# A change to a kernel

A Trainium2 kernel in raw Bass. Each change is traced through the code before it is run; then its result is given, and at the end why.

## The inputs

From the reference program:

~~~python
kernel_name = 'mk_early_fusion_d1_tok_img256_r4_c5a8d3'
~~~

The reference program's inputs, by name, type and shape:

~~~text
x: float32 [4, 64, 128, 64]
txt: float32 [4, 128, 64]
L0_tok_W: float32 [64, 1152]
L0_attn_W_in: float32 [128, 64]
L0_attn_conv_w: float32 [64, 1, 4]
L0_attn_conv_b: float32 [64]
L0_attn_W_bc: float32 [128, 64]
L0_attn_b_bc: float32 [128]
L0_attn_W_lam: float32 [64, 64]
L0_attn_b_lam: float32 [64]
L0_attn_A: float32 [64, 64]
L0_attn_W_out: float32 [64, 64]
L0_ffn_Wq_pk: float32 [64, 512]
L0_ffn_pk_keys: float32 [2, 64, 8, 32]
L0_ffn_Wq: float32 [64, 512]
L0_ffn_keys_table: float32 [32768, 64]
L0_ffn_values_table: float32 [32768, 64]
L0_ffn_Wo: float32 [512, 64]
~~~

## The kernel

This version passes the check below. Parts that the changes do not touch are left out, as marked.

~~~python
from contextlib import ExitStack
import numpy as np
import concourse.bass as bass
from concourse import mybir
F32 = mybir.dt.float32
U32 = mybir.dt.uint32
ALU = mybir.AluOpType
ACT = mybir.ActivationFunctionType
AX = mybir.AxisListType
P = 128
BATCH, CHANNELS, TIME, VARS = 4, 64, 128, 64
PATCH, STRIDE = 16, 8
PATCHES = TIME // STRIDE
FREQS = PATCH // 2 + 1
DIM = 64
TEXT = 128
TOKENS = VARS * PATCHES
LEN = TOKENS + TEXT
TILES = LEN // P
STATE = 64
TAPS = 4
PAIRS = STATE // 2
CHUNKS = 3
CH = LEN // CHUNKS
UNITS = CHUNKS * PAIRS
LAG = 4
HEADS = 8
KEYS = 64
TOP = 16
FOLDED = TOP // 2
KEYDIM = 32
ROW = 2 * DIM
LIMITS = [TOP // (a + 1) for a in range(TOP)]
PLACES = [sum(LIMITS[:a]) for a in range(TOP)]
CANDS = sum(LIMITS)
LOWEST = float(np.finfo(np.float32).min)
MASKED = -1e30
LN_EPS = 1e-5
DECAY_EPS = 1e-6
NORMS = [("in", 0), ("in", 1), ("out", 0), ("in", 2), ("out", 1), ("out", 2)]
PICKS = 4
CREDIT = 2
RANK_STEPS = 25
TICKS = ((5, 5, 4, 4), (5, 5, 4, 0), (4, 4, 4, 4), (4, 4, 4, 4), (0, 0, 0, 0),
         (0, 4, 4, 4), (4, 4, 4, 3), (3, 3, 3, 0), (0, 0, 0, 0))
FOLLOWING = {
# ... lines 47 to 54 left out
def attended(t, s):
    if s:
        return t, s - 1
    return (t - 1, HEADS // 2 - 1) if t else None
def stages(kind):
# ... lines 60 to 79 left out
    for t in range(TILES):
        for s in range(HEADS // 2):
# ... lines 82 to 88 left out
            for stage in FOLLOWING.get((t, s), ()):
                if ahead or stage[0] == "out" and stage[1]:
                    yield stage
        if ahead or t + 2 < TILES:
            yield "sim", t + 2, 0
    yield "step", TILES - 1, (HEADS // 2, range(0))
    yield "finish", TILES - 1, 0
    yield "close", TILES - 1, 0
def wide_steps(kind):
    out = ["weff", "wcomb"] if kind == "first" else []
    for name, a, s in stages(kind):
        if name == "tok":
            out += [("tok", a)]
        elif name == "front":
            out += [("in", a, ("mean", "var", "proj", "gates")[s])]
        elif name == "out" and s:
            out += [("out", a, ("mean", "var")[s - 1])]
        elif name == "sim":
            out += [("sim", a)]
        elif name == "step" and attended(a, s[0]):
            t, pair = attended(a, s[0])
            out += [(what, t, h) for h in (2 * pair, 2 * pair + 1) for what in ("score", "turned")]
    return out
def small_steps(kind, filled):
    out = []
    for name, a, s in stages(kind):
        if name == "query":
            out += [("q", a), ("res", a)]
        elif name == "out" and s == 0:
            out += [("out", a)]
        elif name == "step" and s[0] < HEADS // 2:
            s = s[0]
            out += [] if filled else [("kv", a, 2 * s), ("kv", a, 2 * s + 1)]
            out += [("keys", a, s)]
    return out
class Count:
    def __init__(self, sem, lists):
        self.sem = sem
        self.at = {kind: {key: i for i, key in enumerate(steps)} for kind, steps in lists.items()}
        self.first, self.turn = len(lists["first"]), len(lists["turn"])
    def before(self, kind, b, key):
        i = self.at[kind][key]
        return i if kind == "first" else b * self.turn + (self.first + i)
    def after(self, kind, b, key):
        i = self.at[kind][key] + 1 if key else 0
        return i if kind == "first" else b * self.turn + (self.first + i)
def program(nc, x, text, text_t, w_tok, dft, w_in, conv_w, conv_b, w_bc, b_bc, w_lam, b_lam, decay, w_out,
            w_qpk, keys, w_q, tables, w_o, ident_d, fold_d, causal_d, out):
    kinds = ("first", "turn", "last")
    with ExitStack() as ctx:
        def sb(name, shape, dt=F32):
            return ctx.enter_context(nc.sbuf_tensor(name, shape, dt))
        def ps(name, shape):
            return ctx.enter_context(nc.psum_tensor(name, shape, F32))
        def sem(name):
            return ctx.enter_context(nc.semaphore(name))
# ... lines 145 to 188 left out
        def ring(first, n):
            return [arena[:, (first + i) * CH:(first + i + 1) * CH] for i in range(n)]
# ... lines 191 to 193 left out
        sims = sb("sims", [P, 2 * HEADS, KEYS])
        top_v = sb("top_v", [P, 2 * HEADS, TOP])
        top_i = sb("top_i", [P, 2 * HEADS, TOP], U32)
        idx1 = sb("idx1", [P, HEADS, TOP])
        cand = sb("cand", [P, HEADS, CANDS])
        cand_i = sb("cand_i", [P, HEADS, CANDS])
        best = sb("best", [P, HEADS, TOP])
        best_at = sb("best_at", [P, HEADS, TOP], U32)
        hot = sb("hot", [P, 2, TOP, CANDS])
        row_f = sb("row_f", [P, HEADS, TOP])
        expo = sb("expo", [P, HEADS, TOP])
        zsum = sb("zsum", [P, HEADS])
        zinv = sb("zinv", [P, HEADS])
        row_i = sb("row_i", [P, 3, HEADS * TOP], U32)
        weight = sb("weight", [P, 3, HEADS, TOP])
        rows = sb("rows", [P, HEADS, TOP, ROW])
        vals = sb("vals", [P, TILES, HEADS, DIM])
        k_nat = sb("k_nat", [P, 2, DIM])
# ... lines 212 to 221 left out
        out_s = sb("out_s", [P, DIM])
        rows_flat = rows[:].rearrange("p h j r -> p (h j r)")
        w18 = rows_flat[0:2 * FREQS, 0:DIM * CHANNELS].rearrange("r (o c) -> r o c", o=DIM)
        wqpk_s = rows_flat[0:KEYDIM, 4096:5120].rearrange("d (g i) -> d g i", i=DIM)
# ... lines 226 to 235 left out
        wide_drained = Count(sem("wide_drained"), {k: wide_steps(k) for k in kinds})
        small_filled = Count(sem("small_filled"), {k: small_steps(k, True) for k in kinds})
        small_drained = Count(sem("small_drained"), {k: small_steps(k, False) for k in kinds})
        squared = sem("squared")
        log_ready = sem("log_ready")
        inv_ready = sem("inv_ready")
        newton = sem("newton")
        normed = sem("normed")
        convolved = sem("convolved")
        u_copied = sem("u_copied")
        sig_exp = sem("sig_exp")
        sig_step = sem("sig_step")
        lam_ready = sem("lam_ready")
        lam2_ready = sem("lam2_ready")
        z_log = sem("z_log")
        picked = sem("picked")
        z_ready = sem("z_ready")
        b_ready = sem("b_ready")
        c_ready = sem("c_ready")
        bu_ready = sem("bu_ready")
        scaled = sem("scaled")
        scanned = sem("scanned")
        carried = sem("carried")
        cy_ready = sem("cy_ready")
        y_summed = sem("y_summed")
        gated = sem("gated")
        h1_copied = sem("h1_copied")
        rank_step = sem("rank_step")
        shifted = sem("shifted")
        expo_ready = sem("expo_ready")
        row_i_ready = sem("row_i_ready")
        weight_ready = sem("weight_ready")
        gathered = [sem(f"gathered{h}") for h in range(HEADS)]
        weighted = sem("weighted")
        halved = sem("halved")
        rows_summed = [sem(f"rows_summed{h}") for h in range(HEADS)]
        max_ready = sem("max_ready")
        o_filled = sem("o_filled")
        o_inv = sem("o_inv")
        o_normed = sem("o_normed")
        o_turned = sem("o_turned")
        o_t_ready = sem("o_t_ready")
        fin_filled = sem("fin_filled")
        out_ready = sem("out_ready")
        stored = sem("stored")
        loads = [
            (ident[:], ident_d), (fold[:], fold_d), (causal[:], causal_d), (dft_s[:], dft),
            (w18, w_tok), (wqpk_s, w_qpk), (keys_s, keys),
            (win[:, 0, :], w_in[:, 0:DIM]), (win[:, 1, :], w_in[:, DIM:]), (win[:, 2, :], w_in[:, DIM:]),
            (cw[0:DIM, :], conv_w), (cw[DIM:P, :], conv_w), (cb[0:DIM, :], conv_b), (cb[DIM:P, :], conv_b),
            (wbc[:], w_bc), (bbc[:], b_bc), (wlam[:, 0, :], w_lam), (wlam[:, 1, :], w_lam),
            (blam[0:DIM, :], b_lam), (blam[DIM:P, :], b_lam), (wout, w_out), (raw_a, decay),
            (wq[:], w_q), (wo[:], w_o),
        ]
        def ring_free(eng, s, value):
            if not isinstance(value, int) or value > 0:
                eng.wait_ge(s, value)
        def plain(eng):
            eng.sem_inc(passed, 1)
        def norm_of(i, where, c):
            return len(NORMS) * i + NORMS.index((where, c))
        def cols_of(c):
            return slice(c * CH, (c + 1) * CH)
        def tick_batch(b, v):
            return (b, v) if v < UNITS + LAG else (b + 1, v - UNITS - LAG)
        block = ctx.enter_context(nc.Block())
        @block.sync
        def _(sync):
            for dst, src in loads:
                sync.dma_start(dst, src).then_inc(weights_in, 16)
            def load_half(kind, b, i, half):
# ... lines 307 to 317 left out
                else:
                    last = 64 - STRIDE
                    sync.dma_start(x2[CHANNELS:P, 0:last, :],
                                   x[i, :, lo + STRIDE:TIME, :]).then_inc(x_in[1], 16)
                    sync.dma_start(x2[CHANNELS:P, last:64, :],
                                   x[i, :, TIME - 1:TIME, :].broadcast_to([CHANNELS, STRIDE, VARS])
                                   ).then_inc(x_in[1], 16)
            def store(b, t):
                sync.wait_ge(out_ready, TILES * b + t + 1 + CREDIT)
                sync.dma_start(out[b, t * P:(t + 1) * P, :], out_s[:]).then_inc(stored, 16)
# ... lines 328 to 339 left out
        def _(pool):
# ... lines 341 to 345 left out
            def gather(b):
                for t in range(TILES):
                    g = TILES * b + t
                    pool.wait_ge(row_i_ready, g + 1)
                    for h in range(HEADS):
                        pool.wait_ge(rows_summed[h], g + CREDIT)
                        plain(pool)
                        for j in range(TOP):
                            at = h * TOP + j
                            nc.gpsimd.indirect_dma_start(
                                rows[:, h, j, :], None, tables,
                                bass.IndirectOffsetOnAxis(ap=row_i[:, t % 3, at:at + 1], axis=0),
                            ).then_inc(gathered[h], 16)
            with pool.Fori(0, BATCH - 1) as b:
                gather(b)
            gather(BATCH - 1)
        @block.scalar
        def _(act):
            nc.scalar.preload_act_table_set(EXP_AND_LN)
            act.wait_ge(weights_in, 16 * len(loads))
            act.wait_ge(wide_filled.sem, wide_filled.after("first", 0, "weff"))
            nc.scalar.copy(w_eff[:].rearrange("p k o -> p (k o)"), wide_flat[:, 0:512]).then_inc(wide_drained.sem, 1)
            act.wait_ge(wide_filled.sem, wide_filled.after("first", 0, "wcomb"))
            nc.scalar.copy(wcomb[:], wide_flat[0:DIM, 0:1024]).then_inc(wide_drained.sem, 1)
            act.wait_ge(set_up, 2)
            nc.scalar.activation(sp[1], sp[0], ACT.Exp).then_inc(spread, 1)
            act.wait_ge(set_up, SETUP_STEPS)
            def full(kind, b, key):
                act.wait_ge(wide_filled.sem, wide_filled.after(kind, b, key))
            def inverse_root(kind, b, i, where, c):
                n = norm_of(i, where, c)
                full(kind, b, (where, c, "var"))
                nc.scalar.activation(sq, wide[0:DIM, 0, 0:CH], ACT.Ln, bias=ln_eps[0:DIM, :]).then_inc(log_ready, 1)
                act.wait_ge(log_ready, n + 1)
                nc.scalar.activation(sq, sq, ACT.Exp, scale=-0.5).then_inc(inv_ready, 1)
            def tok(kind, b, i, half):
                full(kind, b, ("tok", half))
                if half == 0:
                    ring_free(act, h1_copied, CHUNKS * i)
                dst = h_t[:, 0:TOKENS].rearrange("o (v n) -> o n v", n=PATCHES)[:, 8 * half:8 * half + 8, :]
                src = wide[0:DIM, 0, :].rearrange("o (n v) -> o n v", v=VARS)
                nc.scalar.copy(dst, src).then_inc(wide_drained.sem, 1)
# ... lines 388 to 402 left out
            def tick(i, u):
                if u >= UNITS:
                    return
                c, p = divmod(u, PAIRS)
                done = UNITS * i + u
                s = sig[:, c * CH:(c + 1) * CH]
                if p == 0:
                    act.wait_ge(sig_step, 2 * (CHUNKS * i + c) + 2)
                ring_free(act, c_ready, done - PICKS + 1)
                nc.scalar.copy(pick[u % PICKS][:], fold[:, 2 * p:2 * p + 2].unsqueeze(2).broadcast_to([P, 2, DIM])
                               ).then_inc(picked, 1)
                ring_free(act, scanned, done - 2)
                nc.scalar.activation(lam_r[u % 3], s, ACT.Exp, scale=coef[:, p:p + 1]).then_inc(lam_ready, 1)
                ring_free(act, scaled, done - 1)
                nc.scalar.activation(z_r[u % 2], s, ACT.Exp, scale=coef2[:, p:p + 1]).then_inc(lam2_ready, 1)
                act.wait_ge(lam2_ready, done + 1)
                nc.scalar.activation(z_r[u % 2], z_r[u % 2], ACT.Ln, bias=one_eps[:], scale=-1.0
                                     ).then_inc(z_log, 1)
                act.wait_ge(z_log, done + 1)
                nc.scalar.activation(z_r[u % 2], z_r[u % 2], ACT.Exp, scale=0.5).then_inc(z_ready, 1)
            def out_of_scan(kind, b, i, c, part):
                if part == 2:
                    inverse_root(kind, b, i, "out", c)
                    act.wait_ge(normed, norm_of(i, "out", c) + 1)
                    nc.scalar.copy(h1_t[:, cols_of(c)], h_t[:, cols_of(c)]).then_inc(h1_copied, 1)
            def query(kind, b, t):
                act.wait_ge(small_filled.sem, small_filled.after(kind, b, ("q", t)))
                nc.scalar.mul(q_t[:].rearrange("p a t -> p (a t)"), small[:], DIM ** -0.5
                              ).then_inc(small_drained.sem, 1)
                act.wait_ge(small_filled.sem, small_filled.after(kind, b, ("res", t)))
                act.wait_ge(out_ready, TILES * b + t - 1 + CREDIT)
                nc.scalar.copy(res[:, t % 3, :], small[:, 0:DIM]).then_inc(small_drained.sem, 1)
            def sim(kind, b, t, g):
                full(kind, b, ("sim", t))
                ring_free(act, rank_step, RANK_STEPS * g)
                nc.scalar.copy(sims[:].rearrange("p g k -> p (g k)"), wide_flat[:, 0:1024]
                               ).then_inc(wide_drained.sem, 1)
            def exponentials(g):
                act.wait_ge(shifted, g + 1)
                ring_free(act, weight_ready, g)
                nc.scalar.activation(expo[:], best[:], ACT.Exp).then_inc(expo_ready, 1)
            def exponential_row(g, t, h):
                act.wait_ge(max_ready, HEADS * g + h + 1)
                nc.scalar.activation(prob[:, 0:(t + 1) * P], wide_flat[:, 0:(t + 1) * P], ACT.Exp,
                                     bias=nmax[:, h:h + 1], accum_out=rsum[:, h:h + 1]
                                     ).then_inc(wide_drained.sem, 1)
            def turned_copy(kind, b, t, h):
                full(kind, b, ("turned", t, h))
                n = (t + 1) * P
                nc.scalar.copy(prob_t[:, 0:n], wide_flat[:, 0:n]).then_inc(wide_drained.sem, 1)
            def row_copy(g, t, h):
                act.wait_ge(rows_summed[h], g + 1 + CREDIT)
                nc.scalar.copy(vals[:, t, h, :], small[:, DIM:ROW])
                nc.scalar.copy(k_nat[:, h % 2, :], small[:, 0:DIM]).then_inc(small_drained.sem, 1)
            def step(kind, b, t, s, ticks):
                g = TILES * b + t
                attending, summing = attended(t, s), s < HEADS // 2
                tt, pair = attending or (None, 0)
                old, new = (2 * pair, 2 * pair + 1), (2 * s, 2 * s + 1)
                def scan(k):
                    if k < len(ticks):
                        tick(*tick_batch(b, ticks[k]))
                if attending:
                    exponential_row(TILES * b + tt, tt, old[0])
                scan(0)
                if attending:
                    turned_copy(kind, b, tt, old[0])
                if summing:
                    row_copy(g, t, new[0])
                scan(1)
                if attending:
                    exponential_row(TILES * b + tt, tt, old[1])
                if summing:
                    row_copy(g, t, new[1])
                    act.wait_ge(small_filled.sem, small_filled.after(kind, b, ("keys", t, s)))
                    nc.scalar.copy(k_t[:, s, t * P:(t + 1) * P], small[:, 0:P]).then_inc(small_drained.sem, 1)
                scan(2)
                if attending:
                    turned_copy(kind, b, tt, old[1])
                scan(3)
                scan(4)
                if s == 2 and (kind == "turn" or t + 1 < TILES):
                    exponentials(g + 1)
            def finish(g):
                act.wait_ge(o_turned, g + 1)
                nc.scalar.copy(o_t[:].rearrange("p c t -> p (c t)"), attn[:]).then_inc(o_t_ready, 1)
            def turn(kind, b):
                for name, a, n in stages(kind):
                    i = b if kind == "first" or name == "out" and a else b + 1
                    if name == "tok":
                        tok(kind, b, i, a)
                    elif name == "front":
                        front(kind, b, i, a, n)
                    elif name == "ticks":
                        for v in n:
                            tick(0, v)
                    elif name == "out":
                        out_of_scan(kind, b, i, a, n)
                    elif name == "query":
                        query(kind, b, a)
                    elif name == "sim":
                        sim(kind, b, a, TILES * b + a)
                    elif name == "rank" and n == 3:
                        exponentials(0)
                    elif name == "step":
                        step(kind, b, a, *n)
                    elif name == "finish":
                        finish(TILES * b + a)
            turn("first", 0)
            with act.Fori(0, BATCH - 1) as b:
                turn("turn", b)
            turn("last", BATCH - 1)
        @block.vector
        def _(dve):
# ... lines 517 to 522 left out
            def step(ins):
                count[0] += 1
                ins.then_inc(set_up, 1)
                dve.wait_ge(set_up, count[0])
            step(nc.vector.tensor_scalar(sp[0], raw_a, -1.0, None, ALU.mult))
            step(nc.vector.tensor_tensor(sp[0], sp[0], raw_a, ALU.min))
            dve.wait_ge(spread, 1)
            step(nc.vector.tensor_scalar(sp[2], sp[1], 2.0, None, ALU.add))
            step(nc.vector.reciprocal(sp[2], sp[2]))
            step(nc.vector.tensor_tensor(sp[1], sp[1], sp[2], ALU.mult))
            step(nc.vector.tensor_tensor(sp[2], sp[1], sp[1], ALU.mult))
            step(nc.vector.tensor_scalar(sp[3], sp[2], 1.0 / SERIES[0], None, ALU.mult))
            for k in SERIES[1:]:
                step(nc.vector.scalar_tensor_tensor(sp[3], sp[3], 1.0 / k, sp[2], ALU.add, ALU.mult))
            step(nc.vector.scalar_tensor_tensor(sp[3], sp[3], 1.0, sp[1], ALU.add, ALU.mult))
            step(nc.vector.tensor_scalar(sp[0], raw_a, 0.0, None, ALU.max))
            step(nc.vector.scalar_tensor_tensor(sp[3], sp[3], 2.0, sp[0], ALU.mult, ALU.add))
            step(nc.vector.tensor_scalar(coef[:], sp[3], -8.0, None, ALU.mult))
            step(nc.vector.tensor_scalar(coef2[:], sp[3], -16.0, None, ALU.mult))
            step(nc.vector.tensor_scalar(nblam[:], blam[:], -1.0, None, ALU.mult))
            assert count[0] == SETUP_STEPS
            dve.wait_ge(pos_ready, 2)
            def full(kind, b, key):
                dve.wait_ge(wide_filled.sem, wide_filled.after(kind, b, key))
            def centre(kind, b, i, where, c):
                full(kind, b, (where, c, "mean"))
                ring_free(dve, normed, norm_of(i, where, c))
                nc.vector.tensor_tensor(xc, h_t[:, cols_of(c)], wide[0:DIM, 0, 0:CH], ALU.subtract
                                        ).then_inc(wide_drained.sem, 1)
                dve.wait_ge(wide_drained.sem, wide_drained.after(kind, b, (where, c, "mean")))
                nc.vector.tensor_tensor(sq, xc, xc, ALU.mult).then_inc(squared, 1)
            def scale(kind, b, i, where, c, dst):
                n = norm_of(i, where, c)
                full(kind, b, (where, c, "var"))
                dve.wait_ge(inv_ready, n + 1)
                nc.vector.tensor_tensor(rr, sq, sq, ALU.mult).then_inc(newton, 1)
                dve.wait_ge(newton, 3 * n + 1)
                nc.vector.scalar_tensor_tensor(rr, wide[0:DIM, 0, 0:CH], LN_EPS, rr, ALU.add, ALU.mult
                                               ).then_inc(wide_drained.sem, 1)
                dve.wait_ge(wide_drained.sem, wide_drained.after(kind, b, (where, c, "var")))
                nc.vector.tensor_scalar(rr, rr, -0.5, 1.5, ALU.mult, ALU.add).then_inc(newton, 1)
                dve.wait_ge(newton, 3 * n + 2)
                nc.vector.tensor_tensor(rr, rr, sq, ALU.mult).then_inc(newton, 1)
                dve.wait_ge(newton, 3 * n + 3)
                nc.vector.tensor_tensor(dst, xc, rr, ALU.mult).then_inc(normed, 1)
            def front(kind, b, i, c, part):
                done = CHUNKS * i + c
# ... lines 570 to 574 left out
                elif part == 2:
                    dve.wait_ge(u_copied, done + 1)
                    lo = c * CH
                    nc.vector.tensor_scalar(u_t[:, cols], upad[:, lo:lo + CH], cw[:, 0:1], cb[:, 0:1],
                                            ALU.mult, ALU.add).then_inc(convolved, 1)
                    for k in range(1, TAPS):
                        dve.wait_ge(convolved, TAPS * done + k)
                        nc.vector.scalar_tensor_tensor(u_t[:, cols], upad[:, lo + k:lo + k + CH], cw[:, k:k + 1],
                                                       u_t[:, cols], ALU.mult, ALU.add).then_inc(convolved, 1)
                else:
                    dve.wait_ge(sig_exp, done + 1)
# ... lines 586 to 590 left out
            def tick(i, v):
                u = v - 1
                if 0 <= u < UNITS:
                    c = u // PAIRS
                    done = UNITS * i + u
                    dve.wait_ge(b_ready, done + 1)
                    ring_free(dve, scanned, done - 2)
                    nc.vector.tensor_tensor(v_r[u % 3], bwide[:, 0:CH], u_t[:, c * CH:(c + 1) * CH],
                                            ALU.mult).then_inc(bu_ready, 1)
                u = v - 4
                if 0 <= u < UNITS:
                    p = u % PAIRS
                    done = UNITS * i + u
                    dve.wait_ge(scanned, done + 1)
                    nc.vector.tensor_copy(carry[:, p:p + 1], hs_r[u % 2][:, CH - 1:CH]).then_inc(carried, 1)
                    dve.wait_ge(c_ready, done + 1)
                    ring_free(dve, y_summed, done - 1)
                    nc.vector.tensor_tensor(cy_r[u % 2], hs_r[u % 2], cwide[:, 0:CH], ALU.mult
                                            ).then_inc(cy_ready, 1)
                u = v - 2
                if 0 <= u < UNITS:
                    done = UNITS * i + u
                    dve.wait_ge(bu_ready, done + 1)
                    dve.wait_ge(z_ready, done + 1)
                    nc.vector.tensor_tensor(v_r[u % 3], z_r[u % 2], v_r[u % 3], ALU.mult).then_inc(scaled, 1)
                u = v - 3
                if 0 <= u < UNITS:
                    c, p = divmod(u, PAIRS)
                    done = UNITS * i + u
                    dve.wait_ge(scaled, done + 1)
                    dve.wait_ge(lam_ready, done + 1)
                    start = 0.0
                    if c:
                        start = carry[:, p:p + 1]
                        dve.wait_ge(carried, UNITS * i + u - PAIRS + 1)
                    ring_free(dve, cy_ready, done - 1)
                    nc.vector.tensor_tensor_scan(hs_r[u % 2], lam_r[u % 3], v_r[u % 3], start,
                                                 ALU.mult, ALU.add).then_inc(scanned, 1)
            def out_of_scan(kind, b, i, c, part):
                cols = cols_of(c)
                if part == 0:
                    dve.wait_ge(y_summed, UNITS * i + (c + 1) * PAIRS)
                    nc.vector.tensor_tensor(gy, gate[:, cols], ysum[DIM:P, 0:CH], ALU.mult).then_inc(gated, 1)
                    dve.wait_ge(small_filled.sem, small_filled.after(kind, b, ("out", c)))
                    nc.vector.tensor_tensor(h_t[:, cols], h_t[:, cols], small[0:DIM, 0:CH], ALU.add
                                            ).then_inc(small_drained.sem, 1)
                elif part == 1:
                    centre(kind, b, i, "out", c)
                else:
                    scale(kind, b, i, "out", c, xn_t[:, cols])
            def rank(kind, b, t, g, piece):
                first = RANK_STEPS * g + RANK_AT[piece]
                count = [0]
                def after(ins):
                    count[0] += 1
                    ins.then_inc(rank_step, 1)
                    dve.wait_ge(rank_step, first + count[0])
                    plain(dve)
                RANK_PIECES[piece](kind, b, t, g, after)
                assert count[0] == RANK_AT[piece + 1] - RANK_AT[piece], (piece, count)
            groups = range(2 * HEADS)
            def first_eight(kind, b, t, g, after):
                dve.wait_ge(wide_drained.sem, wide_drained.after(kind, b, None if kind != "first" and t == 1 else ("sim", t)))
                plain(dve)
                for q in groups:
                    last = nc.vector.max(top_v[:, q, 0:8], sims[:, q, :])
                after(last)
                for q in groups:
                    nc.vector.max_index(top_i[:, q, 0:8], top_v[:, q, 0:8], sims[:, q, :])
                for q in groups:
                    last = nc.vector.match_replace(sims[:, q, :], top_v[:, q, 0:8], sims[:, q, :], LOWEST)
                after(last)
            def pairs(dst, first, second):
                for a in range(5):
                    m, o = LIMITS[a], PLACES[a]
                    nc.vector.tensor_tensor(dst[:, :, o:o + m], second[:, :, 0:m],
                                            first[:, :, a:a + 1].broadcast_to([P, HEADS, m]), ALU.add)
                o = PLACES[5]
                nc.vector.tensor_tensor(
                    dst[:, :, o:o + 6].rearrange("p h (a c) -> p h a c", c=2),
                    second[:, :, 0:2].unsqueeze(2).broadcast_to([P, HEADS, 3, 2]),
                    first[:, :, 5:8].unsqueeze(3).broadcast_to([P, HEADS, 3, 2]), ALU.add)
                return nc.vector.tensor_tensor(dst[:, :, PLACES[8]:], first[:, :, 8:],
                                               second[:, :, 0:1].broadcast_to([P, HEADS, 8]), ALU.add)
            def next_eight(kind, b, t, g, after):
                for q in groups:
                    last = nc.vector.max(top_v[:, q, 8:16], sims[:, q, :])
                after(last)
                for q in groups:
                    last = nc.vector.max_index(top_i[:, q, 8:16], top_v[:, q, 8:16], sims[:, q, :])
                after(last)
                after(nc.vector.tensor_scalar(idx1[:], top_i[:, HEADS:, :], float(KEYS), None, ALU.mult))
                pairs(cand[:], top_v[:, 0:HEADS, :], top_v[:, HEADS:, :])
                after(pairs(cand_i[:], top_i[:, 0:HEADS, :], idx1[:]))
            def best_pairs(kind, b, t, g, after):
                for h in range(HEADS):
                    last = nc.vector.max(best[:, h, 0:8], cand[:, h, :])
                after(last)
                for h in range(HEADS):
                    nc.vector.max_index(best_at[:, h, 0:8], best[:, h, 0:8], cand[:, h, :])
                for h in range(HEADS):
                    last = nc.vector.match_replace(cand[:, h, :], best[:, h, 0:8], cand[:, h, :], LOWEST)
                after(last)
                for h in range(HEADS):
                    last = nc.vector.max(best[:, h, 8:16], cand[:, h, :])
                after(last)
                for h in range(HEADS):
                    last = nc.vector.max_index(best_at[:, h, 8:16], best[:, h, 8:16], cand[:, h, :])
                after(last)
                ring_free(dve, weight_ready, g)
                after(nc.vector.tensor_copy(zinv[:], best[:, :, 0]))
                nc.vector.tensor_tensor(best[:], best[:], zinv[:].unsqueeze(2).broadcast_to([P, HEADS, TOP]),
                                        ALU.subtract).then_inc(shifted, 1)
            def row_numbers(ks, after):
                for k in ks:
                    two = slice(2 * k, 2 * k + 2)
                    shape = [P, 2, TOP, CANDS]
                    after(nc.vector.tensor_tensor(
                        hot[:], best_at[:, two, :].unsqueeze(3).broadcast_to(shape),
                        place[:].unsqueeze(1).unsqueeze(1).broadcast_to(shape), ALU.is_equal))
                    after(nc.vector.tensor_tensor(
                        hot[:], hot[:], cand_i[:, two, :].unsqueeze(2).broadcast_to(shape), ALU.mult))
                    after(nc.vector.tensor_reduce(row_f[:, two, :], hot[:], AX.X, ALU.add))
            def rows_0(kind, b, t, g, after):
                row_numbers((0,), after)
            def rows_1(kind, b, t, g, after):
                row_numbers((1, 2), after)
            def rows_2(kind, b, t, g, after):
                row_numbers((3,), after)
                nc.vector.tensor_tensor(row_i[:, t % 3, :].rearrange("p (h j) -> p h j", j=TOP), row_f[:],
                                        head_base[:].unsqueeze(2).broadcast_to([P, HEADS, TOP]), ALU.add
                                        ).then_inc(row_i_ready, 1)
            def softmax(kind, b, t, g, after):
                dve.wait_ge(expo_ready, g + 1)
                after(nc.vector.tensor_reduce(zsum[:], expo[:], AX.X, ALU.add))
                after(nc.vector.reciprocal(zinv[:], zsum[:]))
                nc.vector.tensor_tensor(weight[:, t % 3, :, :], expo[:],
                                        zinv[:].unsqueeze(2).broadcast_to([P, HEADS, TOP]), ALU.mult
                                        ).then_inc(weight_ready, 1)
            RANK_PIECES = (first_eight, next_eight, best_pairs, rows_0, rows_1, rows_2, softmax)
            RANK_AT = (0, 2, 6, 11, 14, 20, 23, 25)
            assert RANK_AT[-1] == RANK_STEPS
            def step(kind, b, t, s, ticks):
                g = TILES * b + t
                def scan(k):
                    if k < len(ticks):
                        tick(*tick_batch(b, ticks[k]))
                def weigh(h):
                    dve.wait_ge(weight_ready, g + 1)
                    dve.wait_ge(gathered[h], 16 * TOP * (g + 1))
                    nc.vector.tensor_tensor(rows[:, h, :, :], rows[:, h, :, :],
                                            weight[:, t % 3, h, :].unsqueeze(2).broadcast_to([P, TOP, ROW]),
                                            ALU.mult).then_inc(weighted, 1)
                    dve.wait_ge(weighted, HEADS * g + h + 1)
                    nc.vector.tensor_tensor(rows[:, h, 0:FOLDED, :], rows[:, h, 0:FOLDED, :],
                                            rows[:, h, FOLDED:TOP, :], ALU.add).then_inc(halved, 1)
                ranking = s < 4 and (kind == "turn" or t + 1 < TILES)
                attending = attended(t, s)
                tt, pair = attending or (None, 0)
                if attending:
                    row_max(kind, b, tt, 2 * pair)
                scan(0)
                if s < HEADS // 2:
                    weigh(2 * s)
                if s == 1 and t:
                    close(g - 1, t - 1)
                scan(1)
                if s < HEADS // 2:
                    weigh(2 * s + 1)
                if ranking:
                    rank(kind, b, t + 1, g + 1, 2 * s)
                if attending:
                    row_max(kind, b, tt, 2 * pair + 1)
                scan(2)
                if ranking and s < 3:
                    rank(kind, b, t + 1, g + 1, 2 * s + 1)
                scan(3)
                scan(4)
            def row_max(kind, b, t, h):
                full(kind, b, ("score", t, h))
                nc.vector.tensor_reduce(nmax[:, h:h + 1], wide_flat[:, 0:(t + 1) * P], AX.X, ALU.max,
                                        negate=True).then_inc(max_ready, 1)
            def finish(g):
                dve.wait_ge(o_filled, g + 1)
                dve.wait_ge(o_normed, g + CREDIT)
                nc.vector.reciprocal(rinv[:], rsum[:]).then_inc(o_inv, 1)
                dve.wait_ge(o_inv, g + 1)
                nc.vector.tensor_tensor(o_n[:], attn[:].rearrange("p (h d) -> p h d", d=DIM),
                                        rinv[:].unsqueeze(2).broadcast_to([P, HEADS, DIM]), ALU.mult
                                        ).then_inc(o_normed, 1)
            def close(g, t):
                dve.wait_ge(fin_filled, g + 1)
                dve.wait_ge(stored, 16 * (g + CREDIT))
                nc.vector.tensor_tensor(out_s[:], res[:, t % 3, :], attn[:, 0:DIM], ALU.add).then_inc(out_ready, 1)
            def turn(kind, b):
                for name, a, n in stages(kind):
                    i = b if kind == "first" or name == "out" and a else b + 1
                    if name == "front":
                        front(kind, b, i, a, n)
                    elif name == "ticks":
                        for v in n:
                            tick(0, v)
                    elif name == "out":
                        out_of_scan(kind, b, i, a, n)
                    elif name == "rank":
                        for piece in (2 * n, 2 * n + 1)[:1 + (n < 3)]:
                            rank(kind, b, a, a, piece)
                    elif name == "step":
                        step(kind, b, a, *n)
                    elif name == "finish":
                        finish(TILES * b + a)
                    elif name == "close":
                        close(TILES * b + a, a)
            dve.sem_inc(o_normed, CREDIT)
            dve.sem_inc(out_ready, CREDIT)
            turn("first", 0)
            with dve.Fori(0, BATCH - 1) as b:
                turn("turn", b)
            turn("last", BATCH - 1)
        @block.tensor
        def _(pe):
# ... lines 812 to 824 left out
            def free_wide(kind, b, key):
                pe.wait_ge(wide_drained.sem, wide_drained.before(kind, b, key))
                plain(pe)
            def free_small(kind, b, key):
                pe.wait_ge(small_drained.sem, small_drained.before(kind, b, key))
                plain(pe)
            def project(bank, parts, lhs, rhs):
                return nc.tensor.matmul(wide[parts, bank, 0:CH], lhs, rhs, start=True, stop=True)
            def mean_of(kind, b, i, where, c):
                free_wide(kind, b, (where, c, "mean"))
                project(0, slice(0, DIM), mean_w[:], h_t[:, cols_of(c)]).then_inc(wide_filled.sem, 1)
            def variance_of(kind, b, i, where, c):
                pe.wait_ge(squared, norm_of(i, where, c) + 1)
                free_wide(kind, b, (where, c, "var"))
                project(0, slice(0, DIM), mean_w[:], sq).then_inc(wide_filled.sem, 1)
            def tok(kind, b, i, half):
                pe.wait_ge(x_in[half], (32 + 16 * half) * (i + 1))
                free_wide(kind, b, ("tok", half))
                for k in range(STRIDE):
                    mm = nc.tensor.matmul(wide[0:DIM, 0, :], w_eff[:, k, :], x2[:, k:64:STRIDE, :],
                                          start=(k == 0), stop=(k == STRIDE - 1))
                mm.then_inc(wide_filled.sem, 1)
            def front(kind, b, i, c, part):
# ... lines 848 to 859 left out
                else:
# ... lines 861 to 865 left out
                    plain(pe)
            def spread_state(dst, rows, u, c):
                return nc.tensor.matmul(dst[:, 0:CH], pick[u % PICKS][rows, :, :].rearrange("p a b -> p (a b)"),
                                        bc_t[rows, c * CH:(c + 1) * CH], start=True, stop=True)
            def tick(i, v):
                if v < UNITS:
                    ring_free(pe, bu_ready, UNITS * i + v)
                    pe.wait_ge(picked, UNITS * i + v + 1)
                    plain(pe)
                    spread_state(bwide, slice(0, STATE), v, v // PAIRS).then_inc(b_ready, 1)
                u = v - 3
                if 0 <= u < UNITS:
                    ring_free(pe, cy_ready, UNITS * i + u)
                    plain(pe)
                    spread_state(cwide, slice(STATE, P), u, u // PAIRS).then_inc(c_ready, 1)
                u = v - LAG
                if u >= 0:
                    c, p = divmod(u, PAIRS)
                    pe.wait_ge(cy_ready, UNITS * i + u + 1)
                    if p == 0:
                        ring_free(pe, gated, CHUNKS * i + c)
                    nc.tensor.matmul(ysum[DIM:P, 0:CH], fold[:], cy_r[u % 2], start=(p == 0),
                                     stop=(p == PAIRS - 1)).then_inc(y_summed, 1)
            def out_of_scan(kind, b, i, c, part):
                if part == 0:
                    pe.wait_ge(gated, CHUNKS * i + c + 1)
                    free_small(kind, b, ("out", c))
                    nc.tensor.matmul(small[0:DIM, 0:CH], wout, gy, start=True, stop=True
                                     ).then_inc(small_filled.sem, 1)
                elif part == 1:
                    pe.wait_ge(small_drained.sem, small_drained.after(kind, b, ("out", c)))
                    mean_of(kind, b, i, "out", c)
                else:
                    variance_of(kind, b, i, "out", c)
            def query(kind, b, t):
                pe.wait_ge(normed, norm_of(b, "out", t // 3) + 1)
                free_small(kind, b, ("q", t))
                tile = slice(t * P, (t + 1) * P)
                for hp in range(HEADS // 2):
                    mm = nc.tensor.matmul(small[:, hp * P:(hp + 1) * P], wq[:, hp * P:(hp + 1) * P],
                                          xn_t[:, tile], start=True, stop=True)
                mm.then_inc(small_filled.sem, 1)
                pe.wait_ge(h1_copied, CHUNKS * b + t // 3 + 1)
                free_small(kind, b, ("res", t))
                nc.tensor.transpose(small[:, 0:DIM], h1_t[:, tile], ident[DIM:P, DIM:P]
                                    ).then_inc(small_filled.sem, 1)
            def sim(kind, b, t, i):
                pe.wait_ge(normed, norm_of(i, "out", t % TILES // 3) + 1)
                free_wide(kind, b, ("sim", t))
                for n in range(2):
                    mm = nc.tensor.matmul(wide[:, n, :], xn_t[:, (t % TILES) * P:(t % TILES + 1) * P],
                                          wcomb[:, n * 512:(n + 1) * 512], start=True, stop=True)
                mm.then_inc(wide_filled.sem, 1)
            def scores(kind, b, t, h):
                hp, half = h // 2, DIM * (h % 2)
                free_wide(kind, b, ("score", t, h))
                n = (t + 1) * P
                for lo in range(0, n, 512):
                    hi = min(lo + 512, n)
                    mm = nc.tensor.matmul(wide_flat[:, lo:hi], q_t[half:half + DIM, hp, :],
                                          k_t[half:half + DIM, hp, lo:hi], start=True, stop=(hi < n))
                nc.tensor.matmul(wide_flat[:, n - P:n], ident[:], causal[:], start=False, stop=True
                                 ).then_inc(wide_filled.sem, 1)
            def turned(kind, b, t, h):
                free_wide(kind, b, ("turned", t, h))
                for j in range(t + 1):
                    mm = nc.tensor.transpose(wide_flat[:, j * P:(j + 1) * P], prob[:, j * P:(j + 1) * P], ident[:])
                mm.then_inc(wide_filled.sem, 1)
            def attend(kind, b, t, h):
                pe.wait_ge(wide_drained.sem, wide_drained.after(kind, b, ("turned", t, h)))
                if h == 0:
                    pe.wait_ge(out_ready, TILES * b + t + CREDIT)
                for j in range(t + 1):
                    mm = nc.tensor.matmul(attn[:, h * DIM:(h + 1) * DIM], prob_t[:, j * P:(j + 1) * P],
                                          vals[:, j, h, :], start=(j == 0), stop=(j == t))
                if h == HEADS - 1:
                    mm.then_inc(o_filled, 1)
            def row_sum(kind, b, t, h):
                pe.wait_ge(halved, HEADS * (TILES * b + t) + h + 1)
                free_small(kind, b, ("kv", t, h))
                for j in range(FOLDED):
                    mm = nc.tensor.matmul(small[:, 0:ROW], ident[:], rows[:, h, j, :], start=(j == 0),
                                          stop=(j == FOLDED - 1))
                mm.then_inc(rows_summed[h], 1)
            def step(kind, b, t, s, ticks):
                attending, summing = attended(t, s), s < HEADS // 2
                tt, pair = attending or (None, 0)
                old, new = (2 * pair, 2 * pair + 1), (2 * s, 2 * s + 1)
                def scan(k):
                    if k < len(ticks):
                        tick(*tick_batch(b, ticks[k]))
                if attending:
                    pe.wait_ge(small_drained.sem, small_drained.after(kind, b, ("keys", tt, pair)))
                    scores(kind, b, tt, old[0])
                scan(0)
                if attending:
                    turned(kind, b, tt, old[0])
                if summing:
                    row_sum(kind, b, t, new[0])
                if attending:
                    scores(kind, b, tt, old[1])
                scan(1)
                if attending:
                    attend(kind, b, tt, old[0])
                if summing:
                    row_sum(kind, b, t, new[1])
                    free_small(kind, b, ("keys", t, s))
                    nc.tensor.transpose(small[:, 0:P], k_nat[:].rearrange("p h d -> p (h d)"), ident[:]
                                        ).then_inc(small_filled.sem, 1)
                if attending:
                    turned(kind, b, tt, old[1])
                scan(2)
                scan(3)
                scan(4)
                if attending:
                    attend(kind, b, tt, old[1])
            def finish(g):
                pe.wait_ge(o_normed, g + 1 + CREDIT)
                for c in range(HEADS // 2):
                    mm = nc.tensor.transpose(attn[:, c * P:(c + 1) * P],
                                             o_n[:].rearrange("p h d -> p (h d)")[:, c * P:(c + 1) * P], ident[:])
                mm.then_inc(o_turned, 1)
                pe.wait_ge(o_t_ready, g + 1)
                for c in range(HEADS // 2):
                    mm = nc.tensor.matmul(attn[:, 0:DIM], o_t[:, c, :], wo[:, c, :], start=(c == 0),
                                          stop=(c == HEADS // 2 - 1))
                mm.then_inc(fin_filled, 1)
            def turn(kind, b):
                for name, a, n in stages(kind):
                    i = b if kind == "first" or name == "out" and a else b + 1
                    if name == "tok":
                        tok(kind, b, i, a)
                    elif name == "front":
                        front(kind, b, i, a, n)
                    elif name == "ticks":
                        for v in n:
                            tick(0, v)
                    elif name == "out":
                        out_of_scan(kind, b, i, a, n)
                    elif name == "query":
                        query(kind, b, a)
                    elif name == "sim":
                        sim(kind, b, a, b + a // TILES)
                    elif name == "step":
                        step(kind, b, a, *n)
# ... lines 1011 to 1015 left out
            with pe.Fori(0, BATCH - 1) as b:
                turn("turn", b)
            turn("last", BATCH - 1)
EXP_AND_LN = "natural_log_exp_and_others"
SERIES = (17, 15, 13, 11, 9, 7, 5, 3)
SETUP_STEPS = 12 + len(SERIES)
def dft_table():
    angle = 2 * np.pi * np.arange(FREQS)[:, None] * np.arange(PATCH)[None, :] / PATCH
    return (np.concatenate([np.cos(angle), -np.sin(angle)]) / np.sqrt(PATCH)).astype(np.float32)
def kernel(**inputs):
# ... lines 1026 to 1029 left out
    arrays = {
# ... lines 1031 to 1050 left out
        "fold_d": np.tile(np.eye(DIM, dtype=np.float32), (2, 1)),
# ... lines 1052 to 1055 left out
    args = {k[3:]: nc.dram_tensor(k, v.shape, mybir.dt.from_np(v.dtype), kind="ExternalInput").ap()
            for k, v in arrays.items()}
    args["out"] = nc.dram_tensor("out", (BATCH, LEN, DIM), F32, kind="ExternalOutput").ap()
# ... lines 1059 to 1062 left out
~~~

## The check

Each version is built for the chip and then run in the instruction-level simulator with its race detector on. The run must end, and the outputs must be finite and agree with the reference within bounds. A version can fail by a data race, a semaphore race, a deadlock, NaN or inf, wrong values, a read of memory that it has not written, or a refusal by the build. The simulator fills memory that was never written with NaN and refuses most reads of bytes that still belong to an earlier tile.

## Change 1, to the kernel above

~~~diff
--- before.py
+++ after.py
@@ -266,7 +266,8 @@
         row_i_ready = sem("row_i_ready")
         weight_ready = sem("weight_ready")
         gathered = [sem(f"gathered{h}") for h in range(HEADS)]
-        weighted = sem("weighted")
+        weighted_even = sem("weighted_even")
+        weighted_odd = sem("weighted_odd")
         halved = sem("halved")
         rows_summed = [sem(f"rows_summed{h}") for h in range(HEADS)]
         max_ready = sem("max_ready")
@@ -450,6 +451,12 @@
                 full(kind, b, ("turned", t, h))
                 n = (t + 1) * P
                 nc.scalar.copy(prob_t[:, 0:n], wide_flat[:, 0:n]).then_inc(wide_drained.sem, 1)
+            def weigh(g, t, h):
+                act.wait_ge(weight_ready, g + 1)
+                act.wait_ge(gathered[h], 16 * TOP * (g + 1))
+                for j in range(TOP):
+                    last = nc.scalar.mul(rows[:, h, j, :], rows[:, h, j, :], weight[:, t % 3, h, j:j + 1])
+                last.then_inc(weighted_odd, 1)
             def row_copy(g, t, h):
                 act.wait_ge(rows_summed[h], g + 1 + CREDIT)
                 nc.scalar.copy(vals[:, t, h, :], small[:, DIM:ROW])
@@ -462,25 +469,25 @@
                 def scan(k):
                     if k < len(ticks):
                         tick(*tick_batch(b, ticks[k]))
+                scan(0)
                 if attending:
                     exponential_row(TILES * b + tt, tt, old[0])
-                scan(0)
-                if attending:
                     turned_copy(kind, b, tt, old[0])
+                scan(1)
                 if summing:
+                    weigh(g, t, new[1])
                     row_copy(g, t, new[0])
-                scan(1)
+                scan(2)
                 if attending:
                     exponential_row(TILES * b + tt, tt, old[1])
                 if summing:
                     row_copy(g, t, new[1])
                     act.wait_ge(small_filled.sem, small_filled.after(kind, b, ("keys", t, s)))
                     nc.scalar.copy(k_t[:, s, t * P:(t + 1) * P], small[:, 0:P]).then_inc(small_drained.sem, 1)
-                scan(2)
+                scan(3)
+                scan(4)
                 if attending:
                     turned_copy(kind, b, tt, old[1])
-                scan(3)
-                scan(4)
                 if s == 2 and (kind == "turn" or t + 1 < TILES):
                     exponentials(g + 1)
             def finish(g):
@@ -740,32 +747,34 @@
                     dve.wait_ge(gathered[h], 16 * TOP * (g + 1))
                     nc.vector.tensor_tensor(rows[:, h, :, :], rows[:, h, :, :],
                                             weight[:, t % 3, h, :].unsqueeze(2).broadcast_to([P, TOP, ROW]),
-                                            ALU.mult).then_inc(weighted, 1)
-                    dve.wait_ge(weighted, HEADS * g + h + 1)
+                                            ALU.mult).then_inc(weighted_even, 1)
+                def halve(h):
+                    dve.wait_ge((weighted_even, weighted_odd)[h % 2], HEADS // 2 * g + h // 2 + 1)
                     nc.vector.tensor_tensor(rows[:, h, 0:FOLDED, :], rows[:, h, 0:FOLDED, :],
                                             rows[:, h, FOLDED:TOP, :], ALU.add).then_inc(halved, 1)
                 ranking = s < 4 and (kind == "turn" or t + 1 < TILES)
                 attending = attended(t, s)
                 tt, pair = attending or (None, 0)
-                if attending:
-                    row_max(kind, b, tt, 2 * pair)
                 scan(0)
-                if s < HEADS // 2:
-                    weigh(2 * s)
-                if s == 1 and t:
-                    close(g - 1, t - 1)
-                scan(1)
-                if s < HEADS // 2:
-                    weigh(2 * s + 1)
                 if ranking:
                     rank(kind, b, t + 1, g + 1, 2 * s)
                 if attending:
+                    row_max(kind, b, tt, 2 * pair)
+                scan(1)
+                if s < HEADS // 2:
+                    weigh(2 * s)
+                    halve(2 * s)
+                if s == 1 and t:
+                    close(g - 1, t - 1)
+                scan(2)
+                if s < HEADS // 2:
+                    halve(2 * s + 1)
+                if attending:
                     row_max(kind, b, tt, 2 * pair + 1)
-                scan(2)
+                scan(3)
+                scan(4)
                 if ranking and s < 3:
                     rank(kind, b, t + 1, g + 1, 2 * s + 1)
-                scan(3)
-                scan(4)
             def row_max(kind, b, t, h):
                 full(kind, b, ("score", t, h))
                 nc.vector.tensor_reduce(nmax[:, h:h + 1], wide_flat[:, 0:(t + 1) * P], AX.X, ALU.max,
@@ -960,11 +969,12 @@
                 scan(0)
                 if attending:
                     turned(kind, b, tt, old[0])
+                scan(1)
                 if summing:
                     row_sum(kind, b, t, new[0])
                 if attending:
                     scores(kind, b, tt, old[1])
-                scan(1)
+                scan(2)
                 if attending:
                     attend(kind, b, tt, old[0])
                 if summing:
@@ -974,7 +984,6 @@
                                         ).then_inc(small_filled.sem, 1)
                 if attending:
                     turned(kind, b, tt, old[1])
-                scan(2)
                 scan(3)
                 scan(4)
                 if attending:
~~~

### Trace

**Step 1. The hunks in order.**
- Semaphores: `weighted` is replaced by `weighted_even` and `weighted_odd`.
- ScalarE helper `weigh(g, t, h)`: reads `weight[:, t % 3, h, j:j+1]`, rewrites `rows[:, h, j, :]` in place for 16 j, increments `weighted_odd` on the last.
- ScalarE `step`: `scan(0)` precedes the first `exponential_row`; `weigh(new[1])` is added before `row_copy(new[0])`; scans 1 to 4 move; the second `turned_copy` follows `scan(4)`.
- VectorE `step`: `weigh` keeps only even heads, a new `halve` does the fold, and rank pieces, `row_max`, `close` and scans are reordered.
- TensorE `step`: `scan(1)` moves before `row_sum(new[0])`, `scan(2)` before `attend(old[0])`.

**Step 2. Counts of the new semaphores.** TILES = 1152 / 128 = 9. VectorE waits `HEADS // 2 * g + h // 2 + 1`, which parses as 4g + h//2 + 1. At g=0, h=1 the wait is 1, after ScalarE's first increment. At g=0, h=7 it is 4. At g=17, h=5 it is 68+2+1 = 71: seventeen tiles give 68, then heads 1, 3, 5 give 71. At g=35, h=7 it is 144 = 36·4. The even heads count the same. Only ScalarE raises `weighted_odd` and only VectorE raises `weighted_even`, so no wait can be met by a foreign increment. `halved` is still raised by VectorE alone in head order, 8g+h+1, matching `row_sum`. No use of the old name remains in the `step` code.

**Step 3. Is the ScalarE multiply legal?** Its operand is an fp32 SBUF slice [128, 128] and its scale is an fp32 `[P, 1]` slice. The Trainium skill's ScalarE page allows scale as a per-partition pointer operand. No PSUM is involved.

**Step 4. Does the single increment on the sixteenth multiply cover the other fifteen?** The PSUM page states that the ScalarE queue is strict FIFO, and the increment sits on an engine instruction, not on a nop. The sixteen writes are disjoint and none reads another's output. The `vals` copy in `row_copy` likewise has its increment on the following copy. The question closes on the FIFO rule together with the disjoint slices.

**Step 5. Who writes `rows` and `weight` around the new reads?** Gather writes `rows[:, h]` and raises `gathered[h]` by 16·16 per tile; ScalarE waits 256(g+1), the full count. Then `weighted_odd` leads to `halve`, `halved` to `row_sum`, `rows_summed[h]` to the pool's next gather at `g + CREDIT`. Every rewrite of an odd head's rows is behind ScalarE's writes. The part of the pool's stream that is left out is not needed for this chain.
For `weight`, softmax of g writes slot t%3 before `weight_ready` reaches g+1. During step (t, 3) softmax writes slot (t+1)%3, not the slot ScalarE reads. The same slot returns at g+3, long after VectorE waited for `weighted_odd` of g. Nine tiles are a multiple of three, so the batch crossing t=8 to t=0 keeps the rotation.

**Step 6. Does `halve(2s)` have its own wait after the VectorE multiply?** Yes: `dve.wait_ge(weighted_even, ...)` stands before the add. The removed wait `weighted >= HEADS*g+h+1` is thus replaced for both parities. VectorE's removed wait on odd `gathered` is carried through ScalarE.

**Step 7. Can the scan ticks deadlock?** Tick v on VectorE needs TensorE tick v-1 (`b_ready`, `c_ready`) and ScalarE tick v-2 (`z_ready`). ScalarE tick v needs VectorE tick v (`scanned`, `scaled`) and TensorE tick v-1. TensorE tick v needs VectorE tick v and `picked` of v. Each step therefore has to be walked with VectorE leading.
- Before `scan(0)`: TensorE issues scores(old0), whose wide slot was freed by the previous step's last `turned_copy`. VectorE and ScalarE have nothing before it.
- Between scans 0 and 1: VectorE rank piece 2s, then `row_max`, feeds `exponential_row`, then `turned`, then `turned_copy`. TensorE's `turned` is after its `scan(0)`, which needs ScalarE's pick, already issued.
- Between 1 and 2: VectorE weighs and halves 2s; ScalarE weighs 2s+1, needing only pool and softmax; TensorE `row_sum(new[0])` follows its `scan(1)`; `row_copy(new[0])` follows. Scores(old1) need the first `turned_copy`, done earlier.
- Between 2 and 3: `halve(2s+1)` waits for ScalarE's weigh, which preceded ScalarE's `scan(2)`. `row_max(old1)` has its scores already issued. `exponential_row(old1)`, `row_sum(new[1])`, `row_copy(new[1])`, the key transpose and the key copy follow in matching order.
- After scan 4: `turned_copy(old1)` needs TensorE's `turned(old1)`, issued before `scan(3)`. `attend(old1)` follows.
With three ticks scans 3 and 4 vanish, and with none all scans do; the rest of the order stands. In the final (4, range(0)) step summing and ranking are off. No cycle appears.

**Step 8. Moved rank and close.** Rank piece 0 waits for a sim copy made at the previous tile's end, or for the previous turn's total, so moving it ahead of `row_max` blocks nothing. `exponentials(g+1)` at s=2 waits `shifted`, raised in piece 2 at s=1; softmax at s=3 waits for that exponential. `close(g-1)` now sits after `halve(2)` but before VectorE `scan(2)`. At s=1, `attend` of head 0 waits `out_ready >= g + CREDIT` after TensorE `scan(2)`, so close comes first and its read of `attn` is ordered. Close depends on `fin_filled` from the finish stage. Its exact place is in the left-out part of `stages`, but the finish stage runs at the same list position on all three engines.

**Step 9. Are `prob`, `prob_t`, `small` and `k_nat` still ordered?** ScalarE rewrites `prob` for old1 only after `turned_copy(old0)` waited for the transposes. `prob_t` is rewritten after full("turned", old1), issued on TensorE behind `attend(old0)`. The orders kv 2s, kv 2s+1, keys and score, turned, score, turned still match `small_steps` and `wide_steps`. `k_nat` is overwritten after the previous key transpose was waited for. `rsum` column 0 is rewritten only after `max_ready`, which VectorE raises after the reciprocal in finish.

**Step 10. Weighing.** No step gives a fault. The riskiest new access is ScalarE's in-place write of odd `rows`. It is closed before by `act.wait_ge(gathered[h], 16 * TOP * (g + 1))` and after by the `weighted_odd` wait in `halve`. The values are the same fp32 products. The residual risk lies in the unseen part of `stages`. The forecast is a pass.

Verdict before the run: it passes the check (chance of passing: 86 in 100).

### Result

The version passed the check.

## Why change 1 passed

A near version deadlocked:

~~~text
DeadlockException: Deadlock detected!
simulate(): machine quiescent with 9 timeline(s) still parked — deadlock:
  Core 0: ACT waits for PE, PE waits for ACT.
  The program has branches, so an instruction said to be still to come may never run.
  Core 0: ACT is stuck at I-8039 (TensorCopy, kernel.py:453): wide_filled (Sem108) is 21 and must be >= 22. PE I-22902 (Matmult, kernel.py:936) adds 1 on each pass of its loop, and PE is stuck in that loop at I-22918; 327 more instructions would add to it.
[cut]
~~~

From that version to this one:

~~~diff
--- before.py
+++ after.py
@@ -968,7 +968,7 @@
                     scores(kind, b, tt, old[0])
                 scan(0)
-                scan(1)
                 if attending:
                     turned(kind, b, tt, old[0])
+                scan(1)
                 if summing:
                     row_sum(kind, b, t, new[0])
~~~

The easiest break is TensorE's place for `scan(1)` against `turned(kind, b, tt, old[0])`. ScalarE now runs `scan(0)`, `exponential_row`, `turned_copy(old[0])`, then `scan(1)`. Its copy waits on `full(kind, b, ("turned", t, h))`, which only TensorE's transposes satisfy. TensorE's `tick` waits `pe.wait_ge(picked, UNITS * i + v + 1)`, and for the ticks of `scan(1)` ScalarE issues those picks after that copy.

In this version TensorE issues `turned(old[0])` before `scan(1)`. The score it needs is already issued, VectorE's `row_max` comes before its own `scan(1)`, and the copy and then the picks follow.

The near version had `scan(1)` ahead of `turned`. Its message shows ScalarE stuck at a `TensorCopy` with `wide_filled` 21 of 22, and "ACT waits for PE, PE waits for ACT". TensorE's own wait is not printed; likely it is `picked`. The rule comes from the code: each engine runs its stream in order, so blocks that hand work across engines need compatible order in all streams.

The new in-place multiply is held by `act.wait_ge(gathered[h], 16 * TOP * (g + 1))` before it and by the `weighted_odd` wait in `halve` after it.

On a chip. No chip run of this version is shown, and a pass in the simulator leaves that open.

The trace in hindsight. Step 7 decided it: it walked all three streams and placed `turned` between `scan(0)` and `scan(1)` on TensorE, as `turned_copy` stands on ScalarE; the near version broke that order by running `scan(1)` ahead of `turned`. One phrase there is false as a general statement: "whose wide slot was freed by the previous step's last `turned_copy`". At t=0, s=1 the previous step has none, since `attended(0, 0)` is `None`. `free_wide` waits for all earlier wide steps, whatever they are. The finding stands. The counts 71 and 144 recount correctly. Step 9's `rsum` order and step 8's finish order rest on the left-out part of `stages`. The pass settles both for the simulator.

To carry over. When blocks are reordered in several engines' streams that also share a pipelined scan, check for each scan slot that every cross-engine handoff needed before it on one engine is issued before that slot on its producer too.
